# A change to a kernel

A Trainium2 kernel in raw Bass. Each change is traced through the code before it is run; then its result is given, and at the end why.

## The inputs

The reference program's inputs, by name, type and shape:

~~~text
L0_attn_x: float32 [2, 2048, 128]
L0_attn_wq1: float32 [64, 64]
L0_attn_bq1: float32 [64]
L0_attn_wk1: float32 [64, 64]
L0_attn_bk1: float32 [64]
L0_attn_wv1: float32 [64, 64]
L0_attn_bv1: float32 [64]
L0_attn_wo1: float32 [64, 64]
L0_attn_bo1: float32 [64]
L0_attn_wq2: float32 [64, 64]
L0_attn_bq2: float32 [64]
L0_attn_wk2: float32 [64, 64]
L0_attn_bk2: float32 [64]
L0_attn_wv2: float32 [64, 64]
L0_attn_bv2: float32 [64]
L0_attn_wo2: float32 [64, 64]
L0_attn_bo2: float32 [64]
L0_attn_g1: float32 [64]
L0_attn_be1: float32 [64]
L0_attn_g2: float32 [64]
L0_attn_be2: float32 [64]
L0_attn_w_ff1: float32 [512, 128]
L0_attn_b_ff1: float32 [512]
L0_attn_w_ff2: float32 [128, 512]
L0_attn_b_ff2: float32 [128]
L0_attn_g_ff: float32 [128]
L0_attn_be_ff: float32 [128]
L0_ffn_wg: float32 [32, 128]
L0_ffn_w1: float32 [32, 128, 128]
L0_ffn_w2: float32 [32, 128, 128]
L0_ffn_w3: float32 [32, 128, 128]
L0_ffn_sw1: float32 [128, 128]
L0_ffn_sw2: float32 [128, 128]
L0_ffn_sw3: float32 [128, 128]
L1_attn_in_proj_w: float32 [644, 128]
L1_attn_out_proj_w: float32 [128, 256]
L1_attn_A_log: float32 [4]
L1_attn_dt_bias: float32 [4]
L1_attn_Dparam: float32 [4]
L1_attn_ln_w: float32 [256]
L1_attn_ln_b: float32 [256]
L1_attn_ni_w: float32 [128]
L1_attn_ni_b: float32 [128]
L1_attn_no_w: float32 [128]
L1_attn_no_b: float32 [128]
L1_ffn_Wp1: float32 [128, 128]
L1_ffn_bp1: float32 [128]
L1_ffn_Wp2: float32 [128, 8]
L1_ffn_bp2: float32 [8]
L1_ffn_W1: float32 [8, 128, 256]
L1_ffn_b1: float32 [8, 256]
L1_ffn_W2: float32 [8, 256, 128]
L1_ffn_b2: float32 [8, 128]
L1_ffn_Wo: float32 [128, 128]
L1_ffn_bo: float32 [128]
~~~

## The kernel

This version passes the check below. Parts that the changes do not touch are left out, as marked.

~~~python
from contextlib import ExitStack
import concourse.bass as bass
import numpy as np
from concourse import mybir
ALU = mybir.AluOpType
ACT = mybir.ActivationFunctionType
F32 = mybir.dt.float32
BF16 = mybir.dt.bfloat16
X_AX = mybir.AxisListType.X
XY_AX = mybir.AxisListType.XY
P = 128
B, S, D = 2, 2048, 128
N = B * S
NT = N // P
NB = N // 512
TB = NT // NB
H, DK, DH = 8, 8, 64
# ... lines 18 to 26 left out
KROWS = 6 * DK
MAXROWS = 6 * DK
TCH = S // P
STEPS = 2 * TCH
DFF = 512
CHUNKS = 2 * TCH
EXPS, AHEAD = 64, -6
RANK_UNIT, RANK_EXP = 5, 21
RANK_CHUNK = CHUNKS * (RANK_UNIT + 1) + AHEAD + (RANK_EXP + 1) // 2 - 1
E, NG, KTOP, GTOP = 32, 8, 4, 4
CAP = int(1.25 * N * KTOP / E)
# ... lines 38 to 45 left out
GATE_GROUPS = NT // 8
# ... lines 47 to 49 left out
def bank_of(u, e):
    return (EXPS * u + e) % 3
# ... lines 52 to 54 left out
        self.eng, self.sem, self.n, self.base = eng, sem, 0, 0
# ... lines 56 to 80 left out
def after(eng, sem, count):
    if not isinstance(count, int) or count > 0:
        eng.wait_ge(sem, count)
def build(nc, a, out):
    x_v = a["x"].rearrange("b (t p) d -> p (b t) d", p=P)
    out_v = out.rearrange("b (t p) d -> p (b t) d", p=P)
    with ExitStack() as ctx:
        def sb(name, shape, dt=F32):
            return ctx.enter_context(nc.sbuf_tensor(name, shape, dt))
        def sem(name):
            return ctx.enter_context(nc.semaphore(name))
# ... lines 92 to 99 stand in the diff
        bt_d = dram("bt_d", (DS, N))
        ct_d = dram("ct_d", (DS, N))
        lda_d = dram("lda_d", (N, NH1))
        y_d = dram("y_d", (N, DI))
        xe_d = dram("xe_d", (E * CAP, D))
        oe_d = dram("oe_d", (E * CAP + 1, D))
        o_d = dram("o_d", (2, G, 2 * DK, N))
        rl_d = dram("rl_d", (G, N))
        PS = ctx.enter_context(nc.psum_tensor("PS", [P, 8, 512], F32))
        PTF = PS[:, 7, :]
        X = sb("X", [P, NT, D])
# ... lines 111 to 120 left out
        S0 = sb("S0", [P, NT, D])
        VP = sb("VP", [P, NT, P])
        XNT = sb("XNT", [P, N])
        YM = sb("YM", [P, NT, D])
        ews = sb("ews", [P, 4, 3, P])
        EW = [ews[:, i, :, :] for i in range(4)]
        SG = [sb(f"SG{i}", [P, 512]) for i in range(2)]
        HH = [sb(f"HH{i}", [P, 512]) for i in range(2)]
        onesq = sb("onesq", [P, P])
        io = sb("io", [P, E])
        EK = sb("EK", [P, NT, KTOP])
        WK = sb("WK", [P, NT, KTOP])
        ROW = sb("ROW", [P, NT, KTOP])
        ROWI = sb("ROWI", [P, NT, KTOP], mybir.dt.uint32)
# ... lines 135 to 137 left out
        gs = sb("gs", [P, 1, NT])
        gmx = sb("gmx", [P, NT, NG])
        top8 = sb("top8", [P, NT, 8])
        place8 = sb("place8", [P, NT, 8], mybir.dt.uint32)
        waq = sb("waq", [P, 6, TB, P])
        wa = [waq[:, i, :, :] for i in range(6)]
# ... lines 144 to 148 left out
        mvx = sb("mvx", [P, NT, 2])
        stacks = sb("stacks", [P, 8 * S], BF16)
        QS = [stacks[:, i * S:(i + 1) * S] for i in range(4)]
        KS = [stacks[:, (4 + i) * S:(5 + i) * S] for i in range(4)]
# ... lines 153 to 155 left out
        stack_f = stacks[:, :].bitcast(F32)
        gt = [probs[:, i * 1024:(i + 1) * 1024].rearrange("p (t e) -> p t e", e=E) for i in range(6)]
        beaten, rank = (stack_f[:, i * NT * NG:(i + 1) * NT * NG].rearrange("p (t g) -> p t g", g=NG) for i in range(2))
# ... lines 159 to 164 left out
        hots = [by_expert(XNT[:, k * NT * E:(k + 1) * NT * E]) for k in range(KTOP)]
        hot_t, place = (waq[:, i:i + 2, :, :].rearrange("p i t c -> p (i t c)").rearrange("p (t e) -> p t e", e=E) for i in (0, 4))
        gate_room = ews.rearrange("p e m c -> p (e m c)")
        taken, before = (gate_room[:, i:i + 512].bitcast(BF16) for i in (3 * P, 3 * P + 512))
# ... lines 169 to 176 left out
        ZX = [SG[0][:, :], SG[1][:, :], pb(8), pb(11)]
# ... lines 178 to 180 left out
        YS = stacks[:, :].bitcast(F32).rearrange("p (t c) -> p t c", c=DI)
        bs = [sb(f"bs{i}", [P, B, DS]) for i in range(2)]
        DT = sb("DT", [P, NT, NH1])
        dtt = sb("dtt", [P, 2, NT, NH1])
# ... lines 185 to 195 left out
        E2b = [by_head(wa[2 + i].rearrange("p t c -> p (t c)")[:, 0:256].bitcast(BF16)) for i in range(2)]
        XS = [probs[:, 1024:1536], probs[:, 1536:2048], SG[0][:, :], SG[1][:, :]]
        BS = [bs[0][:, :, :], bs[1][:, :, :]] + [probs[:, 4608 + i * B * DS:4608 + (i + 1) * B * DS].rearrange("p (b n) -> p b n", b=B) for i in range(2)]
        BCT = [HH[i // 2][:, i % 2 * 2 * P:(i % 2 + 1) * 2 * P] for i in range(4)]
# ... lines 200 to 223 left out
        GROUPS1 = NT // (2 * GP)
# ... lines 225 to 227 left out
        OE = SG
# ... lines 229 to 237 left out
        YTG = [wa[i].rearrange("p t c -> p (t c)") for i in range(GP)]
        RT = [wa[4], wa[5]]
        HF = [HH, SG]
# ... lines 241 to 244 left out
        ones_set = sem("ones_set")
        xz_ld = [sem(f"xz_ld{i}") for i in range(4)]
        var_ready, std_ready = sem("var_ready"), sem("std_ready")
        NBA = NB - 2
        xn_ready, xnT_ready, xnT_out = sem("xn_ready"), sem("xnT_ready"), sem("xnT_out")
        xct_st = sem("xct_st")
        nrm_ready, xc_ready = sem("nrm_ready"), sem("xc_ready")
# ... lines 252 to 258 stand in the diff
            sem(n) for n in ("vh_ready", "mxs_ready", "mx_done", "spl_ready", "mt_ld"))
        sc_ready, exp_done, pv_done, o_evac = (
            sem(n) for n in ("sc_ready", "exp_done", "pv_done", "o_evac"))
        oe_st = [sem("oe_st0"), sem("oe_st1")]
        at_ld = [sem("at_ld0"), sem("at_ld1")]
        at_sum, r_ready, y_ready, yT_ready, yT_out, f_ready, f_out, ff_ready, at_free = (
            sem(n) for n in ("at_sum", "r_ready", "y_ready", "yT_ready", "yT_out",
# ... lines 266 to 287 left out
        g_b, g_c = HH[0][:, 0:GT], HH[0][:, GT:2 * GT]
        g_dec = HH[1][:, 0:GT * NH1].rearrange("p (t h) -> p t h", h=NH1)
        g_h = wa[5].rearrange("p t c -> p (t c)")[:, 0:DI].rearrange("p (h q) -> p h q", h=NH1)
# ... lines 291 to 294 left out
        fac_ready, sh_ready, sh_gated, product, sh_projected, sh_out, sums_read = (
            sem(n) for n in ("fac_ready", "sh_ready", "sh_gated", "product", "sh_projected", "sh_out", "sums_read"))
        turned = fac_ready
        rT_ready, rT_out, fT_ready, fT_out = sh_ready, sh_gated, sh_projected, sh_out
# ... lines 299 to 308 left out
        cum_done = h_state
        ew_ld = [sem(f"ew_ld{i}") for i in range(4)]
        mh_ready, sg_done, hh_done, mo_ready, g_done, x1_done = (
            sem(n) for n in ("mh_ready", "sg_done", "hh_done", "mo_ready", "g_done", "x1_done"))
        zero_st, staged = sem("zero_st"), sem("staged")
        sc_st = [sem("sc_st0"), sem("sc_st1")]
        xt_ready, xt_out, oe_out = sem("xt_ready"), sem("xt_out"), sem("oe_out")
# ... lines 316 to 332 stand in the diff
        vp_ = VP.rearrange("p t c -> p (t c)")
        hz, hs = vp_[:, 0:512], vp_[0:2 * TCH, 512:512 + S]
        CONSTS0 = [(cst[:, :], "consts"), (hz, "hz"), (hs, "hs")]
        CONSTS = [(wsq[:, :, :], "wsq"), (bcol[:, :], "bcol"), (ones1[:, :], "ones"),
                  (onesq[:, :], "onesq")]
        LEVEL = [4, 5, 6, 0]
        CONSTS1 = [(win[:, :], "win"), (wp[:, :], "wp"), (wo1[:, :], "wo1"),
                   (r1[:, :], "r1"), (io1[:, :], "io1")]
        NCONST1 = len(CONSTS1) + 5
# ... lines 342 to 351 stand in the diff
            return affine[:, i, :].unsqueeze(1).broadcast_to([P, TB, P])
        block = ctx.enter_context(nc.Block())
        def load_weights(sp, e):
            sp.dma_start(EW[e % 4][:, :, :], a["ew"][e:e + 1].rearrange("o p m c -> (o p) m c")).then_inc(ew_ld[e % 4], 16)
        def load_tokens(sp, e):
            sp.dma_start(xe_in[e % 4], xe_d[e * CAP:(e + 1) * CAP, :].rearrange("(t p) d -> p t d", p=P)).then_inc(tile_ld[e % 4], 16)
        @block.sync
        def _(sp):
            def hold(sem_, count):
                after(sp, sem_, count)
                if not isinstance(count, int):
                    sp.sem_inc(passed, 1)
# ... lines 364 to 372 left out
            for dst, src in CONSTS0:
                sp.dma_start(dst, a[src]).then_inc(c0_ld, 16)
            sp.dma_start(io[:, :], a["io"].partition_broadcast(P)).then_inc(c0_ld, 16)
            for dst, src in CONSTS:
                sp.dma_start(dst, a[src]).then_inc(c_ld, 16)
            sp.dma_start(bvb[:, :], a["bv"].partition_broadcast(P)).then_inc(c_ld, 16)
            hold(ones_set, 5)
            for i in range(8):
                if i > 0:
                    half = slice(64 * (i % 2) + KROWS, 64 * (i % 2) + KROWS + 3)
                    sp.dma_start(KS[i // 2][half, :], KS[0][KROWS:KROWS + 3, :]).then_inc(qk_ld[i // 2], 16)
            hold(h_out, TCH // TB)
# ... lines 385 to 411 stand in the diff
                    row = o
                    for r in range(3):
                        n = 3 - r
                        q_src = ql_d[r, bass.ds(g * DK, DK), b * S:(b + 1) * S].unsqueeze(0).broadcast_to([n, DK, S])
                        sp.dma_start(QS[w][row:row + n * DK, :], q_src).then_inc(qk_ld[w], 16)
                        k_src = kl_d[0:n, bass.ds(g * DK, DK), b * S:(b + 1) * S]
                        sp.dma_start(KS[w][row:row + n * DK, :], k_src).then_inc(qk_ld[w], 16)
                        row += n * DK
            def store_half(u, g, b, half):
                hold(o_evac, 2 * u + half + 1)
                for jg in range(4):
                    col = b * S + half * 1024 + (jg % 2) * 512
# ... lines 424 to 426 left out
            def load_max(u, w, half, trip):
# ... lines 428 to 434 left out
                for o in (0, 64):
                    sp.dma_start(QS[w][o + KROWS:o + KROWS + 3, S // 2 * half:S // 2 * (half + 1)], mT[half][0:3 * TCH // 2, :]).then_inc(m_ld[w], 16)
# ... lines 437 to 442 left out
            def load_late():
                hold(c_ld, 16 * NCONST)
                hold(sh_out, NB)
                for dst, src in CONSTS_LATE:
                    sp.dma_start(dst, a[src]).then_inc(c_ld, 16)
# ... lines 448 to 450 left out
            def group(k, last=False, clear=False):
                for w in range(4):
# ... lines 453 to 467 left out
                    if last and w == 2:
                        for i in range(2):
                            hold(sc_st[i], 64 * NT // 2)
# ... lines 471 to 480 left out
            for j in range(NB):
                for odd in range(2):
                    sp.dma_start(LS[odd][G * j:G * j + G, :], o_d[odd, :, DK, j * 512:(j + 1) * 512]).then_inc(at_ld[0], 16)
# ... lines 484 to 487 left out
            def load_attn(j):
                c = slice(j * 512, (j + 1) * 512)
                for i in range(2):
                    sp.dma_start(AT[j % 2][i], o_d[i, :, 0:DK, c]).then_inc(at_ld[j % 2], 16)
                sp.dma_start(AT[j % 2][2], rl_d[:, c].unsqueeze(1).broadcast_to([G, DK, 512])).then_inc(at_ld[j % 2], 16)
# ... lines 493 to 504 left out
            def store_proj(j):
                hold(bct_out, j + 1)
                sp.dma_start(bt_d[:, j * 512:(j + 1) * 512], HH[j % 2][0:DS, :]).then_inc(bct_st, 16)
                sp.dma_start(ct_d[:, j * 512:(j + 1) * 512], HH[j % 2][DS:2 * DS, :]).then_inc(bct_st, 16)
# ... lines 509 to 556 left out
            for w in range(2):
                hold(zx_st[w], 32 * NT // 2)
# ... lines 559 to 571 left out
            with sp.If(sp.value_load(flag[:, :], min_val=0, max_val=1) > 0):
                sp.dma_start(lda_d.rearrange("(t p) h -> p t h", p=P), DT[:, :, :]).then_inc(lda_st, 16)
                hold(lda_st, 16)
                def clip_io(k):
                    hold(g_hc_done, k)
                    hold(g_mm, 2 * k)
                    for b in range(B):
                        tok = bass.ds(k * GT + b * S, GT)
# ... lines 580 to 585 left out
                    for b in range(B):
                        sp.dma_start(y_d[bass.ds(k * GT + b * S, GT), :].rearrange("t c -> (t c)").unsqueeze(0), g_y[b:b + 1, :]).then_inc(g_st, 16)
                repeat(sp, S // GT, clip_io)
                hold(g_st, 16 * B * S // GT)
                sp.dma_start(YS, y_d.rearrange("(t p) c -> p t c", p=P)).then_inc(g_st, 16)
                hold(g_st, 16 * B * S // GT + 16)
# ... lines 592 to 604 left out
        def _(v):
# ... lines 606 to 632 left out
            v.wait_ge(nrm_ready, NB)
            for j in range(NBA, NB):
                norm_x(j)
            v.wait_ge(id_ld, 32)
            v.wait_ge(c0_ld, 16 * NCONST0)
            def remainder(j):
                w = j % 2
                if j == 0:
# ... lines 641 to 647 stand in the diff
            def third(j):
                v.wait_ge(part1, j + 1)
                v.tensor_tensor(part(KPARTS, 2, j % 4), KREST[j % 2], part(KPARTS, 1, j % 4), ALU.subtract).then_inc(part2k, 1)
            L, SC, M, T1 = gt[0][:, :, :], gt[1][:, :, :], gt[2][:, :, :], gt[3][:, :, :]
            for h in range(2):
                v.wait_ge(lg_ready, h + 1)
                v.transpose(T1[:, 16 * h:16 * (h + 1), :].rearrange("p t e -> p (t e)"), PS[:, 2 + h, :]).then_inc(turned, 1)
            v.wait_ge(turned, 2)
            tok = lambda col: col.unsqueeze(2).broadcast_to([P, NT, E])
            s0 = gs[:, 0, :]
            link(v.tensor_reduce(s0, T1, X_AX, ALU.max))
            v.tensor_tensor(L, T1, tok(s0), ALU.subtract).then_inc(exp_in, 1)
# ... lines 660 to 667 left out
            for d in range(1, NG):
                first, second = slice(0, NG - d), slice(d, NG)
                link(v.tensor_tensor(beaten[:, :, first], GM[:, :, first], GM[:, :, second], ALU.is_ge))
                link(v.tensor_tensor(rank[:, :, second], rank[:, :, second], beaten[:, :, first], ALU.add))
                link(v.tensor_tensor(rank[:, :, first], rank[:, :, first], beaten[:, :, first], ALU.subtract))
            remainder(0)
            link(v.tensor_tensor(rank, rank, io[:, 0:NG].unsqueeze(1).broadcast_to([P, NT, NG]), ALU.subtract))
            link(v.tensor_scalar(rank, rank, GTOP - 0.5 - (NG - 1) + 64.0, 4.0, ALU.is_lt, ALU.mult))
            link(v.tensor_scalar(rank, rank, -2.0, None, ALU.add))
            keep = flat(rank).unsqueeze(2).broadcast_to([P, NT * NG, E // NG])
            g4 = lambda t: t.rearrange("p t (g q) -> p (t g) q", g=NG)
# ... lines 679 to 694 stand in the diff
                after(v, spl_ready, 2 * uu + half - 1)
                v.tensor_reduce(nmx[:, 0, tiles], mxp[:, tiles, :], X_AX, ALU.max, negate=True).then_inc(nmx_ready, 1)
            for uu in range(UNITS):
# ... lines 698 to 705 stand in the diff
                        negated(uu, 0)
            negated(UNITS - 1, 1)
            def expert_h(e, w):
                v.wait_ge(sg_done, e + 1)
                after(v, mo_ready, e - 1)
                halves = lambda t: t.rearrange("p (h c) -> p h c", h=2)
                v.tensor_tensor(halves(hhe[w % 2]), halves(sge[w % 2]), PS[:, 4:6, 0:CAP // 2], ALU.mult).then_inc(hh_done, 1)
# ... lines 713 to 717 left out
            def sum_weights():
# ... lines 719 to 723 left out
                link(v.tensor_tensor(WK[:, :, :], WK[:, :, :], s0.unsqueeze(2).broadcast_to([P, NT, KTOP]), ALU.mult))
# ... lines 725 to 732 left out
            def stats(src, groups, bn, agg):
                for t in range(groups):
                    ins = v.bn_stats(bn[:, t, :], src(t))
# ... lines 736 to 739 left out
            def apply(what, dst, src, groups, agg):
                v.wait_ge(std_ready, NORM[what])
                link(v.reciprocal(agg[:, 0:groups, 1:2], agg[:, 0:groups, 1:2]))
                for t in range(groups):
                    ins = v.tensor_scalar(dst(t), src(t), agg[:, t, 0:1], agg[:, t, 1:2], ALU.subtract, ALU.mult)
# ... lines 745 to 761 left out
            def ff_apply(j):
                link(apply(("ff", j), lambda t: wa[1][:, t, :], ff, TB, mvf))
                link(v.tensor_tensor(wa[1][:, :, :], wa[1][:, :, :], aff(0), ALU.mult))
                v.tensor_tensor(S0[:, TB * j:TB * j + TB, :], wa[1][:, :, :], aff(1), ALU.add).then_inc(at_free, 1)
# ... lines 766 to 823 left out
            t4 = lambda i: alog[:, i, :].unsqueeze(1).broadcast_to([P, NT, NH1])
# ... lines 825 to 831 left out
            v.tensor_tensor(q0, q0, b_(r_), ALU.subtract).then_inc(exp_in, 1)
# ... lines 833 to 907 left out
            with v.If(v.value_load(flag[:, :], min_val=0, max_val=1) > 0):
# ... lines 909 to 925 left out
                repeat(v, S // GT, clip_steps, cchain)
                v.wait_ge(g_st, 16 * B * S // GT + 16)
# ... lines 928 to 965 left out
            def normed(s):
                mb, o8 = mvB[s % 2], S2[:, 2 * GP * s:2 * GP * (s + 1), :]
                inverse(mb, ROOT[("b", s)])
                for t in range(2 * GP):
                    ins = v.tensor_scalar(o8[:, t, :], o8[:, t, :], mb[:, t, 0:1], mb[:, t, 1:2], ALU.subtract, ALU.mult)
# ... lines 971 to 985 left out
            for s in range(GROUPS1 + 2):
# ... lines 987 to 1001 left out
                elif s == GROUPS1:
                    gate_in(2 * s - 1)
                elif s > GROUPS1:
# ... lines 1005 to 1009 left out
        def _(act):
# ... lines 1011 to 1019 left out
            def turned_x(j):
                act.wait_ge(xnT_ready, j + 1)
                act.activation(XNT[:, j * 512:(j + 1) * 512], PS[:, j % 2, :], ACT.Copy).then_inc(xnT_out, 1)
# ... lines 1023 to 1034 left out
            def level_out(q):
                act.wait_ge(h_level, q + 1)
                for b in range(B):
                    ins = act.activation(XC[DH:P, b * S + q * 512:b * S + (q + 1) * 512], PS[b * DH:(b + 1) * DH, LEVEL[q], :], ACT.Copy)
                ins.then_inc(h_out, 1)
            act.wait_ge(exp_in, 1)
            act.activation(gt[1][:, :, :], gt[0][:, :, :], ACT.Exp).then_inc(exp_out, 1)
            act.wait_ge(h_state, 1)
            act.activation(hsb[:, :], PS[0:2 * TCH, 7, 0:P], ACT.Copy).then_inc(h_carried, 1)
            for q in range(TCH // TB):
                level_out(q)
# ... lines 1046 to 1053 stand in the diff
            def middle(j):
                act.wait_ge(rest, j + 1)
# ... lines 1056 to 1077 stand in the diff
                after(act, oe_st[half], 64 * u)
                act.activation(OE[half][:, :], OB, ACT.Copy).then_inc(o_evac, 1)
            def unit_exp(u, w, trip, final):
                freed = -3
                for e in range(EXPS):
                    need = (e - 2) // 4 - 1 if e < RING - 2 else (e - RING) // 4 + 1
                    if need > freed:
                        freed = need
                        after(act, pv_done, TCH * u + need)
                    act.wait_ge(sc_ready, EXPS * u + e + 1)
# ... lines 1088 to 1096 stand in the diff
                        act.activation(place.rearrange("p t e -> p (t e)"), MXB[RANK_CHUNK % 2].rearrange("p a c -> p (a c)"), ACT.Copy).then_inc(sums_read, 1)
                if final:
                    evac(u, 0, 1)
            def group_exp(k, last=False):
                for w in range(4):
                    unit_exp(4 * k + w, w, k, last and w == 3)
            act.wait_ge(xct_st, 16)
            for j in range(NB + 1):
# ... lines 1105 to 1112 stand in the diff
            for k in range(GROUPS):
                group_exp(k, k == GROUPS - 1)
            def turned(e, w):
                act.wait_ge(xt_ready, e + 1)
                after(act, mh_ready, e - 1)
                act.activation(xeT[w % 2], PS[:, 0:2, :].rearrange("p a c -> p (a c)")[:, 0:CAP], ACT.Copy).then_inc(xt_out, 1)
            def experts(k, last=False):
                for w in range(4):
# ... lines 1121 to 1125 left out
                    act.activation(sge[w % 2].rearrange("p (h c) -> p h c", h=2), PS[:, 2:4, 0:CAP // 2], ACT.Silu).then_inc(sg_done, 1)
# ... lines 1127 to 1131 left out
            def root(what, dst, src):
                act.wait_ge(var_ready, NORM[what])
                act.activation(dst, src, ACT.Sqrt, bias=EPS_COL).then_inc(std_ready, 1)
            def attn_turned(j):
                act.wait_ge(yT_ready, j + 1)
                act.activation(f_(wa[3]), PS[:, 1, :], ACT.Identity, scale=ATTN_G, bias=ATTN_B).then_inc(yT_out, 1)
# ... lines 1138 to 1149 left out
            def gate_y(j):
                act.wait_ge(y_sum, j + 1)
                act.activation(YM[:, TB * j:TB * j + TB, :], YM[:, TB * j:TB * j + TB, :], ACT.Silu).then_inc(g_done, 1)
# ... lines 1153 to 1165 left out
            def proj_in(j):
                act.wait_ge(xnT_ready, NB + j + 1)
                act.activation(XNT[:, j * 512:(j + 1) * 512], PS[:, 6, :], ACT.Copy).then_inc(xnT_out, 1)
# ... lines 1169 to 1171 left out
            def b_c_out(j):
                act.wait_ge(bct_ready, j + 1)
                after(act, bct_st, 32 * (j - 1))
                act.activation(HH[j % 2][:, :], PS[:, 6, :], ACT.Copy).then_inc(bct_out, 1)
            def b_dt_out(j):
                act.wait_ge(bd_ready, j + 1)
                tiles = PS[:, 4, 0:TB * (DS + NH1)].rearrange("p (t c) -> p t c", t=TB)
                for i in range(2):
                    after(act, b_st[i], 16 * j)
                    act.activation(bs[i][:, :, :], tiles[:, 2 * i:2 * i + 2, 0:DS], ACT.Copy)
                act.activation(DT[:, TB * j:TB * j + TB, :], tiles[:, :, DS:DS + NH1], ACT.Copy).then_inc(bd_out, 1)
            def z_x_out(j, half):
                for t in (2 * half, 2 * half + 1):
# ... lines 1185 to 1188 left out
                    act.activation(ZX[t][:, 0:DI], bank[:, 0:DI], ACT.Silu).then_inc(zx_out, 1)
                    act.activation(ZX[t][:, DI:2 * DI], bank[:, DI:2 * DI], ACT.Copy).then_inc(zx_out, 1)
# ... lines 1191 to 1257 left out
            def chunk_exps(c):
# ... lines 1259 to 1272 left out
                act.activation(DMb[w][:, :, 1:P], DM[:, :, 0:P - 1], ACT.Copy)
                act.activation(DMb[w][:, :, 0:1], DM[:, :, P - 1:P], ACT.Copy).then_inc(opb_ready, 1)
            def chunk_out(c):
                act.wait_ge(yc_ready, c + 1)
                act.activation(YS.rearrange("p (b c) n -> p b c n", b=B)[:, :, c:c + 1, :],
                               PS[:, 3:5, 0:DI].unsqueeze(2), ACT.Copy).then_inc(y_out, 1)
                act.wait_ge(c_done, c + 1)
                for b in range(B):
                    act.activation(VR[b * DS:b * DS + 1, :, :], PS[0:1, 5 + b, :].rearrange("p (h t) -> p h t", h=NH1), ACT.Copy).then_inc(vr_out, 1)
# ... lines 1282 to 1287 left out
            with act.If(act.value_load(flag[:, :], min_val=0, max_val=1) > 0):
                def clip_out(k):
                    act.wait_ge(g_ld, 8 * 16 * (k + 1))
                    act.activation(HH[1][:, 0:GT * NH1], HH[1][:, 0:GT * NH1], ACT.Exp).then_inc(g_dec_done, 1)
                    for i in range(2):
# ... lines 1293 to 1295 left out
                        act.activation(g_y[:, i * 2048:(i + 1) * 2048], PS[0:B, 0:4, :].rearrange("p a c -> p (a c)"), ACT.Copy).then_inc(g_y_out, 1)
                repeat(act, S // GT, clip_out)
            def turned_out(k):
                act.wait_ge(yT_ready, NB + k + 1)
                after(act, pr_ready, k - GP + 1)
                act.activation(YTG[k % GP], PS[:, k % 2, :], ACT.Copy).then_inc(yT_out, 1)
# ... lines 1302 to 1310 left out
            def silu(j):
                act.wait_ge(gin_ready, j + 1)
                xn = f_(XN2[:, TB * j:TB * (j + 1), :])
                act.activation(xn, xn, ACT.Silu).then_inc(g_ready, 1)
# ... lines 1315 to 1349 left out
        def _(pool):
# ... lines 1351 to 1353 left out
            pool.memset(KS[0][32:64, :], 1.0).then_inc(ones_set, 1)
            pool.wait_ge(ones_set, 5)
            pool.memset(zt[:, :], 0.0).then_inc(ones_set, 1)
            pool.wait_ge(ones_set, 6)
            pool.wait_ge(nrm_ready, NB)
            for j in range(NB):
                pool.wait_ge(xnT_out, j + 1)
# ... lines 1361 to 1366 stand in the diff
                after(pool, sh_projected, j - 1)
                pool.tensor_tensor(SHH[j % 2], SHG[j % 2], SHV[j % 2], ALU.mult).then_inc(product, 1)
            pool.wait_ge(v_out, NB)
            pool.wait_ge(c_ld, 16 * NCONST)
            def stage_rows(t, i, count, src, dst):
                pool.tensor_copy(rows_s[i][:, :].unsqueeze(1), ROWI[:, bass.ds(t, 1), :]).then_inc(staged, 1)
                pool.tensor_copy(dst, src).then_inc(staged, 1)
# ... lines 1374 to 1376 left out
            def largest(uu, half):
                tiles = slice(TCH // 2 * half, TCH // 2 * (half + 1))
                first, second = nmx[:, 0, tiles], nmx[:, 1, tiles]
                pool.wait_ge(nmx_ready, 2 * uu + half + 1)
                after(pool, mt_ld, 16 * (2 * uu + half - 1))
                plink(pool.tensor_copy(spl[:, half, 0, :], first))
                plink(pool.tensor_tensor(second, first, spl[:, half, 0, :], ALU.subtract))
                plink(pool.tensor_copy(spl[:, half, 1, :], second))
                pool.tensor_tensor(spl[:, half, 2, :], second, spl[:, half, 1, :], ALU.subtract).then_inc(spl_ready, 1)
            def values(u):
                w, g = u % 4, u // 2
                after(pool, pv_done, TCH * (u - 3))
                pool.tensor_tensor(VH[w][:, :, 0:DK], VP[:, (w % 2) * TCH:(w % 2 + 1) * TCH, g * DK:(g + 1) * DK],
                                   bvb[:, g * DK:(g + 1) * DK].unsqueeze(1).broadcast_to([P, TCH, DK]), ALU.add).then_inc(vh_ready, 1)
# ... lines 1391 to 1397 left out
                        if i + n:
                            pool.wait_ge(pv_done, TCH * (u - 3) + 2 * (KTOP * i + n))
                        if n == 1:
                            largest(u - 3 + i, 1 - i)
                        pool.indirect_dma_start(xe_d, bass.IndirectOffsetOnAxis(rows_s[i][:, n:n + 1], 0), xn_s[i][:, :], None,
                                                bounds_check=E * CAP - 1, oob_is_err=False).then_inc(sc_st[i], 16)
            rlink = plink
# ... lines 1405 to 1413 stand in the diff
                rlink(pool.tensor_copy(EK[:, :, :], place8[:, :, 0:KTOP]))
                rlink(pool.tensor_scalar(EK[:, :, :], EK[:, :, :], -64.0, None, ALU.add))
            def chosen(k):
                rlink(pool.tensor_tensor(hot_t, numbers, EK[:, :, k:k + 1].broadcast_to([P, NT, E]), ALU.subtract))
                rlink(pool.tensor_scalar(hots[k], hot_t, 0.0, None, ALU.is_equal))
            def chosen_any():
                rlink(pool.tensor_tensor(hot_t, hots[0], hots[1], ALU.add))
# ... lines 1421 to 1428 left out
            def fold(src, into):
                n = E // 2
                while n > 1:
                    rlink(pool.tensor_tensor(hot_t[:, :, 0:n], src[:, :, 0:n], src[:, :, n:2 * n], ALU.add))
                    src, n = hot_t, n // 2
# ... lines 1434 to 1439 left out
            def end_rows():
                kept_k, base, row = hot_t[:, :, 0:KTOP], hot_t[:, :, KTOP:2 * KTOP], ROW[:, :, :]
# ... lines 1442 to 1446 left out
                rlink(pool.tensor_scalar(kept_k, row, CAP + 0.5, None, ALU.is_lt))
                rlink(pool.tensor_tensor(WK[:, :, :], WK[:, :, :], kept_k, ALU.mult))
                rlink(pool.tensor_scalar(base, EK[:, :, :], float(CAP), float(64 * CAP - 1 - E * CAP), ALU.mult, ALU.add))
                rlink(pool.tensor_tensor(row, row, base, ALU.add))
                rlink(pool.tensor_tensor(row, row, kept_k, ALU.mult))
                rlink(pool.tensor_scalar(row, row, float(E * CAP), None, ALU.add))
                pool.tensor_copy(ROWI[:, :, :], row).then_inc(rows_done, 1)
# ... lines 1454 to 1461 left out
            def rows_step(n):
                if n < KTOP:
                    chosen(n)
                elif n == KTOP:
                    chosen_any()
                elif n <= KTOP + 2:
                    counted(n - KTOP - 1)
                elif 2 * RANK_UNIT + 2 <= n < 2 * RANK_UNIT + 2 + KTOP:
                    row_of(n - 2 * RANK_UNIT - 2)
                elif n == 2 * RANK_UNIT + 2 + KTOP:
# ... lines 1472 to 1485 left out
            for uu in range(UNITS - 3, UNITS):
                largest(uu, 1)
                if uu + 1 < UNITS:
                    largest(uu + 1, 0)
            for i in range(2):
                pool.wait_ge(sc_st[i], 64 * NT // 2)
                pool.wait_ge(oes_st[i], 16 * E // 2)
            pool.wait_ge(vh_ready, UNITS)
            for t in range(NT):
# ... lines 1495 to 1512 left out
        def _(pe):
# ... lines 1514 to 1523 left out
            def logits(j):
                pe.wait_ge(xnT_out, NB // 2 * (j + 1))
                half = XNT[:, j * 2048:(j + 1) * 2048].rearrange("d (t q r) -> d q t r", q=4, r=E)
# ... lines 1527 to 1560 left out
            def values(j):
                after(pe, v_out, j - 1)
                if j == 1:
                    pe.wait_ge(h_out, TCH // TB)
                for t in range(TB * j, TB * (j + 1)):
                    mm = pe.matmul(PS[:, 1 - j % 2, t % TB * P:(t % TB + 1) * P], XC[:, t * P:(t + 1) * P], wsq[:, 2, :], start=True, stop=True)
                mm.then_inc(v_ready, 1)
            for j in range(NB):
# ... lines 1569 to 1577 stand in the diff
                pe.wait_ge(product, j + 1)
                after(pe, sh_out, j - 1)
                for t in range(TB):
# ... lines 1581 to 1593 stand in the diff
                for h in range(2):
                    pe.matmul(MXB[RANK_CHUNK % 2][:, h, :], upto16, taken[:, h * 512:(h + 1) * 512], start=True, stop=False)
                    mm = pe.matmul(MXB[RANK_CHUNK % 2][:, h, :], ones16, before[:, h * 512:(h + 1) * 512], start=False, stop=True)
                mm.then_inc(lg_ready, 1)
            def max_scores(uu, n, w):
                if not (isinstance(uu, int) and CHUNKS * uu + n < 2):
                    pe.wait_ge(mx_done, CHUNKS * uu + n - 1)
                else:
                    pe.wait_ge(rest, NB - 1 + n)
                if CHUNKS * uu + n == RANK_CHUNK:
                    pe.wait_ge(sums_read, 1)
                for i in range(2):
                    o, key = 64 * i, 1024 * (n % 2) + 512 * i
                    mm = pe.matmul(MXB[n % 2][:, i, :], QS[w][o:o + MAXROWS, (n // 2) * P:(n // 2 + 1) * P], KS[w][o:o + MAXROWS, key:key + 512],
                                   start=True, stop=True)
                mm.then_inc(mxs_ready, 1)
            def weigh(u, pair, w, half):
                if half == 0:
                    pe.wait_ge(exp_done, EXPS * u + 4 * pair + 4)
                    if pair % (TCH // 2) == 0:
                        after(pe, o_evac, 2 * u + pair // (TCH // 2))
                c = 256 * half
                for odd in range(2):
                    kt = (2 * pair + odd) % TCH
                    for qb in range(2):
                        jg = 2 * odd + qb
                        at = (6 * (w % 2) + 4 * pair + jg) % RING * 512 + c
                        mm = pe.matmul(OB[32 * jg:32 * jg + 32, c:c + 256], VH[w][:, kt, :], probs[:, at:at + 256],
                                       start=(kt < 2 and half == 0), stop=(kt >= TCH - 2 and half == 1))
                if half == 1:
                    mm.then_inc(pv_done, 1)
            def max_chunk(m):
                u, n = divmod(m, CHUNKS)
                if n == 0:
# ... lines 1628 to 1634 stand in the diff
            pe.wait_ge(sh_out, NB)
            weighed, chunk = 0, CHUNKS + AHEAD
            for u in range(UNITS):
                w, final = u % 4, u == UNITS - 1
                for e in range(EXPS):
                    if e % (EXPS // 2) == 0:
                        pe.wait_ge(m_ld[w], 64 * (u // 4) + 32 * (e // (EXPS // 2) + 1))
                    after(pe, exp_done, EXPS * u + e - 2)
                    o, kt, q0 = 64 * (e % 2), e // 2 % TCH, e // 2 // TCH * 1024 + e % 2 * 512
                    pe.matmul(PS[:, bank_of(u, e), :], KS[w][o:o + KROWS + 3, kt * P:(kt + 1) * P], QS[w][o:o + KROWS + 3, q0:q0 + 512],
                              start=True, stop=True).then_inc(sc_ready, 1)
                    if u == RANK_UNIT and e == RANK_EXP:
                        ranks()
                    elif u == RANK_UNIT and e == RANK_EXP + 1:
                        pass
                    elif chunk < min(CHUNKS * UNITS, CHUNKS * (u + 1) + AHEAD + CHUNKS * (e + 1) // EXPS):
                        max_chunk(chunk)
# ... lines 1652 to 1661 stand in the diff
            pe.wait_ge(mx_done, CHUNKS * UNITS)
            def turn_tokens(e, w, trip):
                pe.wait_ge(tile_ld[w], 16 * (trip + 1))
                after(pe, xt_out, e)
                for t in range(CAP // P):
                    mm = pe.transpose(PS[:, t // TB, (t % TB) * P:(t % TB + 1) * P], xe_in[w][:, t, :], ident[:, :])
                mm.then_inc(xt_ready, 1)
            def expert_out(e, w):
                pe.wait_ge(hh_done, e + 1)
                after(pe, oe_out, e)
                for t in range(CAP // P):
                    o = PS[:, 6, t * P:(t + 1) * P] if t < TB else PTF[:, 0:P]
                    mm = pe.matmul(o, hhe[w % 2][:, t * P:(t + 1) * P], EW[w][:, 2, :], start=True, stop=True)
                mm.then_inc(mo_ready, 1)
            def experts(k, last=False):
                for w in range(4):
# ... lines 1678 to 1683 left out
                    for m in range(2):
                        for h in range(2):
                            mm = pe.matmul(PS[:, 2 + 2 * m + h, 0:CAP // 2], EW[w][:, m, :], xeT[w % 2][:, h * CAP // 2:(h + 1) * CAP // 2], start=True, stop=True)
# ... lines 1687 to 1698 left out
            each = lambda row: row.unsqueeze(1).broadcast_to([1, TB, P])
# ... lines 1700 to 1715 left out
            def ff_in(j, half):
                pe.wait_ge(yT_out, j + 1)
                for f in (2 * half, 2 * half + 1):
                    after(pe, f_out, 4 * j + f - 1)
                    pe.matmul(PS[:, 2 + f % 2, :], wff1[:, f * P:(f + 1) * P], f_(wa[3]), start=True, stop=True).then_inc(f_ready, 1)
            def ff_out(j):
                after(pe, at_free, j)
                pe.matmul(PTF, ident[:, :], f_(wa[3]), start=True, stop=False)
# ... lines 1724 to 1754 left out
            def router_in():
                pe.wait_ge(xnT_out, 2 * NB)
                pe.wait_ge(f_out, 4 * NB)
                pe.matmul(PS[:, 2, 256:256 + B], wp[:, 0:P], XNT.rearrange("p (b s) -> p b s", b=B)[:, :, S - 1], start=True, stop=True).then_inc(a1_ready, 1)
# ... lines 1759 to 1772 left out
            def z_x(j, half):
                for t in (2 * half, 2 * half + 1):
                    if t == 1:
                        pe.wait_ge(bd_out, j + 1)
                    elif t > 1:
# ... lines 1778 to 1877 left out
            pe.wait_ge(zx_out, 2 * NT)
# ... lines 1879 to 1887 left out
            with pe.If(pe.value_load(flag[:, :], min_val=0, max_val=1) > 0):
# ... lines 1889 to 1896 left out
                repeat(pe, S // GT, clip_mm)
                pe.wait_ge(g_y_out, 2 * S // GT)
# ... lines 1899 to 1914 left out
            def hidden(m):
                after(pe, fh_out, 2 * m)
                for f in range(2):
                    pe.matmul(PS[:, 4 + f, :], SW1[m // (NB // B)][:, f * P:(f + 1) * P], XNT[:, m * 512:(m + 1) * 512], start=True, stop=True).then_inc(fh_ready, 1)
# ... lines 1919 to 1946 left out
def holt_constants():
    al, be = np.float64(ALPHA), np.float64(BETA)
# ... lines 1949 to 1953 left out
    level = np.zeros((P, P))
    for t in range(P):
        for s in range(t + 1):
            level[s, t] = (pw[t - s] @ g)[0]
# ... lines 1958 to 1970 left out
    return level, end, states.reshape(P, 2 * TCH * TCH), carried.reshape(2 * TCH, TCH * P)
_OUTS = [((2, 2048, 128), 'float32')]
def layout(x):
    f = np.float32
    g = lambda n: np.asarray(x[n])
    def pair(name, transpose=True):
# ... lines 1977 to 1981 left out
    level, end, states, carried = holt_constants()
    wi = g("L1_attn_in_proj_w")
    tri = np.triu(np.ones((P, P)))
    d = {
        "x": g("L0_attn_x"),
        "ident": np.eye(P, dtype=f),
        "consts": np.concatenate([level, end, tri, np.repeat(np.eye(B), DS, axis=0), 1 - tri], axis=1).astype(f),
        "hz": states.astype(f),
        "hs": carried.astype(f),
        "wsq": np.stack([pair("wq"), pair("wk"), pair("wv"), pair("wo")], axis=1),
# ... lines 1992 to 2028 left out
~~~

## The check

Each version is built for the chip and then run in the instruction-level simulator with its race detector on. The run must end, and the outputs must be finite and agree with the reference within bounds. A version can fail by a data race, a semaphore race, a deadlock, NaN or inf, wrong values, a read of memory that it has not written, or a refusal by the build. The simulator fills memory that was never written with NaN and refuses most reads of bytes that still belong to an earlier tile.

## Change 1, to the kernel above

~~~diff
--- before.py
+++ after.py
@@ -92,8 +92,8 @@
         def dram(name, shape, dt=F32):
             return nc.dram_tensor(name, shape, dt, kind="Internal").ap()
         xct_d = dram("xct_d", (P, N))
-        ql_d = dram("ql_d", (3, P, N), BF16)
-        kl_d = dram("kl_d", (3, P, N), BF16)
+        qkl_d = dram("qkl_d", (6, P, N), BF16)
+        ql_d, kl_d = qkl_d[0:3], qkl_d[3:6]
         zs_d = dram("zs_d", (N, DI))
         xs_d = dram("xs_d", (N, DI))
         b_d = dram("b_d", (N, DS))
@@ -252,7 +252,7 @@
         h_state, h_out = sem("h_state"), sem("h_out")
         qk_ready, v_ready, v_out, part0, rest, part1, part2, part2k = (
             sem(n) for n in ("qk_ready", "v_ready", "v_out", "part0", "rest", "part1", "part2", "part2k"))
-        ql_st, kl_st = sem("ql_st"), sem("kl_st")
+        qkl_st = sem("qkl_st")
         qk_ld = [sem(f"qk_ld{i}") for i in range(4)]
         m_ld = [sem(f"m_ld{i}") for i in range(4)]
         vh_ready, mxs_ready, mx_done, spl_ready, mt_ld = (
@@ -316,17 +316,16 @@
         oes_st = [sem("oes_st0"), sem("oes_st1")]
         ga_ld = [sem("ga_ld0"), sem("ga_ld1")]
         rl_st, y_sum = sem("rl_st"), sem("y_sum")
-        QREST, KREST = ([wa[n].rearrange("p t c -> p (t c)"), wa[n + 3].rearrange("p t c -> p (t c)")] for n in (1, 2))
+        QREST, KREST = ([t[:, :] for t in room] for room in (HH, SG))
         XC = YM.rearrange("p t c -> p (t c)")
         XN_B = S0.rearrange("p (b t) d -> p b t d", b=B)
-        halves16 = [t.bitcast(BF16) for t in (HH[0][:, :], HH[1][:, :], SG[0][:, :], SG[1][:, :],
-                                              wa[0].rearrange("p t c -> p (t c)"), wa[3].rearrange("p t c -> p (t c)"))]
         ews_flat = ews.rearrange("p e m c -> p (e m c)")
         aff_flat = affine.rearrange("p i c -> p (i c)")
         SHG = [ews_flat[:, 3 * P + i * 512:3 * P + (i + 1) * 512] for i in range(2)]
         SHV = [aff_flat[:, i * 512:(i + 1) * 512] for i in range(2)]
+        waq16 = waq.rearrange("p i t c -> p (i t c)").bitcast(BF16)
         SHH = [wff[:, i * 512:(i + 1) * 512] for i in range(2)]
-        QPARTS, KPARTS = halves16[0:3], halves16[3:6]
+        QPARTS, KPARTS = 0, 3
         MXB = [PS[:, 4:6, :], PS[:, 6:8, :]]
         OB = PS[:, 3, :]
         YB = [wa[2], wa[4]]
@@ -342,10 +341,12 @@
         CONSTS_LATE = [(wff1[:, :], "wff1"), (wff2[:, :, :], "wff2")] + CONSTS1[1:]
         NCONST0, NCONST = len(CONSTS0) + 1, len(CONSTS) + 1
         NLATE = NCONST + len(CONSTS_LATE) + 3
+        def parts_of(w):
+            return waq16[:, w * 3072:(w + 1) * 3072] if w < 2 else stacks[:, S + (w - 2) * 3072:S + (w - 1) * 3072]
+        def shared_bank(j):
+            return 2 if j == 0 else 0
         def part(parts, level, w):
-            if w < 2:
-                return parts[level][:, w * 512:(w + 1) * 512]
-            return QS[1 + level][:, ((parts is KPARTS) * 2 + w - 2) * 512:((parts is KPARTS) * 2 + w - 1) * 512]
+            return parts_of(w)[:, (parts + level) * 512:(parts + level + 1) * 512]
         def f_(t):
             return t.rearrange("p t c -> p (t c)")
         def aff(i):
@@ -385,27 +386,26 @@
             hold(xc_ready, NB)
             sp.dma_start(xct_d, XC).then_inc(xct_st, 16)
             def store_parts(j):
-                hold(part2k, j + 1)
+                if j < NB // 2:
+                    hold(part2k, j + 1)
                 hold(part2, j + 1)
-                for parts, src, stored in ((ql_d, QPARTS, ql_st), (kl_d, KPARTS, kl_st)):
-                    hold(stored, 48 * j)
-                    for lv in range(3):
-                        sp.dma_start(parts[lv, :, j * 512:(j + 1) * 512], part(src, lv, j % 4)).then_inc(stored, 16)
-            def load_first_queries():
-                hold(ql_st, 48 * NB // 2)
+                hold(qkl_st, 16 * j)
+                sp.dma_start(qkl_d[:, :, j * 512:(j + 1) * 512].rearrange("l p c -> p l c"), parts_of(j % 4).rearrange("p (l c) -> p l c", l=6)).then_inc(qkl_st, 16)
+            def load_first():
+                hold(qkl_st, 16 * NB // 2)
                 for o in (0, 64):
                     row = o
                     for r in range(3):
                         n = 3 - r
                         sp.dma_start(QS[0][row:row + n * DK, :], ql_d[r, 0:DK, 0:S].unsqueeze(0).broadcast_to([n, DK, S])).then_inc(qk_ld[0], 16)
+                        sp.dma_start(KS[0][row:row + n * DK, :], kl_d[0:n, 0:DK, 0:S]).then_inc(qk_ld[0], 16)
                         row += n * DK
             for j in range(NB // 2):
                 store_parts(j)
-            load_first_queries()
+            load_first()
             for j in range(NB // 2, NB):
                 store_parts(j)
-            hold(ql_st, 48 * NB)
-            hold(kl_st, 48 * NB)
+            hold(qkl_st, 16 * NB)
             def load_unit(u, g, b, w):
                 hold(pv_done, TCH * (u - 3))
                 for o in (0, 64):
@@ -641,7 +641,7 @@
                     v.wait_ge(c_ld, 16 * NCONST)
                 v.wait_ge(part0, j + 1)
                 after(v, part2, j - 1)
-                after(v, part2k, j - 1)
+                after(v, part2k, min(j - 1, NB // 2))
                 for n, (left, parts) in enumerate(((QREST, QPARTS), (KREST, KPARTS))):
                     ins = v.scalar_tensor_tensor(left[w], PS[:, 4 + 2 * w + n, :], bcol[:, n:n + 1], part(parts, 0, j % 4), ALU.add, ALU.subtract)
                 ins.then_inc(rest, 1)
@@ -679,16 +679,16 @@
             remainder(1)
             link(v.tensor_tensor(g4(M), g4(SC), keep, ALU.min))
             for j in range(2, NB):
-                third(j - 2)
-                if j < 4:
-                    for t in range(NT // 2 * (j - 2), NT // 2 * (j - 1)):
+                if j < NB // 2 + 2:
+                    third(j - 2)
+                if j in (NB - 3, NB - 2):
+                    for t in range(NT // 2 * (j - NB + 3), NT // 2 * (j - NB + 4)):
                         ins = v.max(top8[:, t, :], M[:, t, :])
                     link(ins)
-                else:
-                    for t in range(NT // 4 * (j - 4), NT // 4 * (j - 3)):
-                        v.max_index(place8[:, t, :], top8[:, t, :], M[:, t, :])
                 remainder(j)
-            third(NB - 2)
+            for t in range(NT):
+                ins = v.max_index(place8[:, t, :], top8[:, t, :], M[:, t, :])
+            ins.then_inc(part2k, 1)
             def negated(uu, half):
                 tiles = slice(TCH // 2 * half, TCH // 2 * (half + 1))
                 v.wait_ge(mx_done, CHUNKS * uu + CHUNKS // 2 * (half + 1))
@@ -698,8 +698,6 @@
                 for n in range(CHUNKS):
                     v.wait_ge(mxs_ready, CHUNKS * uu + n + 1)
                     v.tensor_reduce(mxp[:, n // 2, n % 2:n % 2 + 1], MXB[n % 2].rearrange("p a c -> p (a c)"), X_AX, ALU.max).then_inc(mx_done, 1)
-                    if n == 0 and uu == 0:
-                        third(NB - 1)
                     if n == 0 and uu > 0:
                         negated(uu - 1, 1)
                     if n == CHUNKS // 2:
@@ -1046,8 +1044,7 @@
             act.wait_ge(c_ld, 16 * NCONST)
             def lead(j):
                 act.wait_ge(qk_ready, j + 1)
-                after(act, ql_st, 48 * (j - 3))
-                after(act, kl_st, 48 * (j - 3))
+                after(act, qkl_st, 16 * (j - 3))
                 for n, parts in enumerate((QPARTS, KPARTS)):
                     ins = act.activation(part(parts, 0, j % 4), PS[:, 4 + 2 * (j % 2) + n, :], ACT.Identity, bias=bcol[:, n:n + 1])
                 ins.then_inc(part0, 1)
@@ -1056,22 +1053,12 @@
                 for left, parts in ((QREST, QPARTS), (KREST, KPARTS)):
                     ins = act.activation(part(parts, 1, j % 4), left[j % 2], ACT.Copy)
                 ins.then_inc(part1, 1)
-            def load_first_keys():
-                act.wait_ge(kl_st, 48 * NB // 2)
-                for o in (0, 64):
-                    row = o
-                    for r in range(3):
-                        n = 3 - r
-                        act.dma_start(KS[0][row:row + n * DK, :], kl_d[0:n, 0:DK, 0:S]).then_inc(qk_ld[0], 16)
-                        row += n * DK
             for j in range(NB):
                 lead(j)
                 if j > 0:
                     middle(j - 1)
                 act.wait_ge(v_ready, j + 1)
                 act.activation(VP[:, TB * j:TB * (j + 1), :], PS[:, 1 - j % 2, :].rearrange("p (t c) -> p t c", c=P), ACT.Copy).then_inc(v_out, 1)
-                if j == NB - 2:
-                    load_first_keys()
             middle(NB - 1)
             def evac(u, trip_halves, half):
                 act.wait_ge(pv_done, TCH * u + TCH // 2 * (half + 1))
@@ -1088,9 +1075,9 @@
                     at = (6 * (w % 2) + e) % RING * 512
                     act.activation(probs[:, at:at + 512], PS[:, bank_of(u, e), :], ACT.Exp,
                                    scale=float(1.0 / np.sqrt(np.float32(DK)))).then_inc(exp_done, 1)
-                    if e == 2 and u > 0:
+                    if e == 4 and u > 0:
                         evac(u - 1, 0, 1)
-                    if e == 35:
+                    if e == 36:
                         evac(u, 0, 0)
                     if u == RANK_UNIT and e == RANK_EXP:
                         act.wait_ge(lg_ready, 3)
@@ -1105,8 +1092,8 @@
                 if j < NB:
                     act.wait_ge(sh_ready, j + 1)
                     after(act, product, j - 1)
-                    act.activation(SHG[j % 2], PS[:, 0, :], ACT.Silu)
-                    act.activation(SHV[j % 2], PS[:, 1, :], ACT.Copy).then_inc(sh_gated, 1)
+                    act.activation(SHG[j % 2], PS[:, shared_bank(j), :], ACT.Silu)
+                    act.activation(SHV[j % 2], PS[:, shared_bank(j) + 1, :], ACT.Copy).then_inc(sh_gated, 1)
                 if j > 0:
                     act.wait_ge(sh_projected, j)
                     act.activation(YM[:, TB * (j - 1):TB * j, :], PS[:, 2 + (j - 1) % 2, :].rearrange("p (t d) -> p t d", d=D), ACT.Copy).then_inc(sh_out, 1)
@@ -1361,6 +1348,8 @@
                 pool.tensor_copy(XC[0:DH, j * 512:(j + 1) * 512], XNT[0:DH, j * 512:(j + 1) * 512]).then_inc(xc_ready, 1)
             for j in range(NB):
                 pool.wait_ge(part1, j + 1)
+                if j >= NB // 2:
+                    pool.tensor_tensor(part(KPARTS, 2, j % 4), KREST[j % 2], part(KPARTS, 1, j % 4), ALU.subtract)
                 pool.tensor_tensor(part(QPARTS, 2, j % 4), QREST[j % 2], part(QPARTS, 1, j % 4), ALU.subtract).then_inc(part2, 1)
             def gated_product(j):
                 pool.wait_ge(sh_gated, j + 1)
@@ -1405,9 +1394,8 @@
             tokens = lambda col: col.unsqueeze(2).broadcast_to([P, NT, E])
             numbers = io[:, :].unsqueeze(1).broadcast_to([P, NT, E])
             def begin_rows():
-                pool.wait_ge(part2k, NB)
-                pool.wait_ge(ql_st, 48 * NB)
-                pool.wait_ge(kl_st, 48 * NB)
+                pool.wait_ge(part2k, NB // 2 + 1)
+                pool.wait_ge(qkl_st, 16 * NB)
                 rlink(pool.tensor_copy(upto16, TRI))
                 rlink(pool.tensor_copy(ones16, onesq[:, :]))
                 rlink(pool.tensor_copy(WK[:, :, :], top8[:, :, 0:KTOP]))
@@ -1569,9 +1557,11 @@
                 qk(j)
                 values(j)
             def shared_in(j, n):
-                if n == 0:
-                    after(pe, sh_gated, j)
-                mm = pe.matmul(PS[:, n, :], EW[0][:, n, :], XNT[:, j * 512:(j + 1) * 512], start=True, stop=True)
+                if n == 0 and j > 1:
+                    pe.wait_ge(sh_gated, j)
+                if n == 0 and j == 1:
+                    pe.wait_ge(v_out, NB)
+                mm = pe.matmul(PS[:, shared_bank(j) + n, :], EW[0][:, n, :], XNT[:, j * 512:(j + 1) * 512], start=True, stop=True)
                 if n == 1:
                     mm.then_inc(sh_ready, 1)
             def shared_project(j):
@@ -1581,13 +1571,15 @@
                     mm = pe.matmul(PS[:, 2 + j % 2, t * P:(t + 1) * P], SHH[j % 2][:, t * P:(t + 1) * P], EW[0][:, 2, :], start=True, stop=True)
                 mm.then_inc(sh_projected, 1)
             def shared(m):
-                j, step = divmod(m, 3)
-                if step < 2 and j < NB:
-                    shared_in(j, step)
-                elif step == 2 and 0 < j < NB:
-                    shared_project(j - 1)
+                j, step = divmod(m - 1, 4)
+                if m == 0:
+                    shared_project(0)
                 elif m == CHUNKS + AHEAD - 1:
                     shared_project(NB - 1)
+                elif step < 2:
+                    shared_in(j + 2, step)
+                elif step == 2:
+                    shared_project(j + 1)
             def ranks():
                 pe.wait_ge(cum_done, 2)
                 pe.wait_ge(mx_done, RANK_CHUNK - 1)
@@ -1628,7 +1620,9 @@
                     pe.wait_ge(qk_ld[u % 4], 192 * (u // 4 + 1) + (32 if u % 4 else 16))
                 max_scores(u, n, u % 4)
             pe.wait_ge(ew_ld[0], 16)
-            pe.wait_ge(v_out, NB)
+            for j in range(2):
+                for n in range(2):
+                    shared_in(j, n)
             for m in range(CHUNKS + AHEAD):
                 max_chunk(m)
                 shared(m)
@@ -1652,10 +1646,11 @@
                         chunk += 1
                     if e == 1:
                         pe.wait_ge(vh_ready, u + 1)
-                    wu, pair = divmod(weighed // 2, TCH)
-                    if e % 2 == 1 and EXPS * wu + 4 * pair + 4 <= EXPS * u + e:
-                        weigh(wu, pair, wu % 4, weighed % 2)
-                        weighed += 1
+                    for turns in range({5: 0, 7: 2}.get(e % (EXPS // 2), e % 2)):
+                        wu, pair = divmod(weighed // 2, TCH)
+                        if EXPS * wu + 4 * pair + 4 <= EXPS * u + e:
+                            weigh(wu, pair, wu % 4, weighed % 2)
+                            weighed += 1
             for m in range(weighed, 2 * TCH * UNITS):
                 weigh(UNITS - 1, m // 2 % TCH, 3, m % 2)
             pe.wait_ge(exp_done, EXPS * UNITS)
~~~

### Trace

1. Hunks in diff order.
 - `qkl_d` (6,P,N) replaces `ql_d`/`kl_d`, which become slices of it.
 - Semaphore `qkl_st` replaces `ql_st`/`kl_st`.
 - `QREST`/`KREST` move from `wa[1,4,2,5]` to `HH`/`SG`; the part buffers move into all of `waq` (slots 0, 1) and `stacks` columns 2048..8191 (slots 2, 3). `shared_bank` is added.
 - SP stores one 6-level DMA per block; `load_first` takes over the key loads.
 - `remainder` caps its `part2k` wait.
 - DVE runs `third` only for blocks 0..3, with `max` at j=5,6 and `max_index` after the loop.
 - ACT `lead` waits on `qkl_st` and loses its key DMAs; evacuations move to e==4 and e==36; the shared expert reads `shared_bank`.
 - Pool computes the K level 2 for j>=4; `begin_rows` waits `part2k` 5.
 - PE issues shared inputs 0 and 1 early, renumbers the rest, and reshapes the `weigh` turns.

2. Part layout. `waq` holds 6*4*128 = 3072 fp32 = 6144 bf16, so slots 0 and 1 are 0..3071 and 3072..6143, exactly full. Slot 2 is stacks 2048..5119 and slot 3 is 5120..8191, i.e. QS[1]..QS[3]; QS[0] and KS[0] stay untouched. `(parts + level) * 512` with QPARTS=0 and KPARTS=3 orders q0..q2,k0..k2, which is the order of `qkl_d[0:3], qkl_d[3:6]`. Both DMA sides are [128,6,512] bf16, with partitions in dim 0 on the SBUF side. Shapes agree.

3. Can a slot be overwritten before its store? `lead(j)` waits `16 * (j - 3)`: j=4 waits 16 (store 0), j=7 waits 64 (store 3). Levels 1 and 2 follow level 0 through `rest` and `part1`. Each store holds `qkl_st` at 16*j, so only one is in flight, and no intermediate engine count can satisfy a wait: per the Trainium skill's DMA page only the full 16 means landed, and that is what every wait uses.

4. Does the store see every level? For j<4 it holds `part2k` j+1 (DVE K level 2) and `part2` j+1 (Pool Q level 2). For j>=4 Pool issues K level 2 first, then Q level 2 with `.then_inc(part2, 1)`. Could the increment fire with the K write still running? Both instructions cover the same partitions, and the skill's GPSIMD page has each core finish its share of N before N+1 and completion wait for all eight cores. The hazard named there is reading another core's partitions; the reader here is a DMA behind the semaphore. Operands are SBUF only, as in the Q subtraction.

5. Reuse of KREST. `remainder(j)` writes KREST[j%2], last used by block j-2. j=2 waits part2>=1, part2k>=1 (`third(0)` ran just before). j=5 waits part2k min(4,4)=4; `third(3)` runs at j=5 before it. j=6 waits part2>=5, covering Pool's K read of block 4; j=7 waits part2>=6, part2k 4. ACT's reads precede `part1`, which Pool waited for.

6. Does the chain stall? `third(j-2)` at j=2..5 yields stores 0..3; `lead(4)` needs store 0, hence `third(0)`, issued before `remainder(4)` needs `part0` 5. `lead(7)` needs store 3, hence `third(3)` at j=5. `middle(j-1)` follows `lead(j)`, so `part1` arrives in time. No cycle.

7. Top-8. j=NB-3=5 handles t 0..15 and j=6 handles 16..31, each ending with `link(ins)`; then 32 `max_index`. The last one raises `part2k` to 5, as `begin_rows` expects. M lies in probs[2048:3072], ring slots 4 and 5: might unit 0's exponentials overwrite it first? They need `sc_ready`, whose scores need `m_ld[0]`; those come from `spl`, from `nmx_ready`, from DVE's `negated`, which follows `max_index`. Ordered.

8. `load_first`. It holds 64, covering tokens 0..2047 of Q and K. `beaten`/`rank` sit in QS[0] columns 0..1023; their last read (`keep` in M) precedes `third(0)`, so stores order it. `qk_ld[0]` gets 12*16 plus the ones copy, 208, as PE waits. Key rows 0..47 and 64..111 avoid the ones rows 48..50. The removed ACT wait went with the removed DMAs.

9. HH and SG reuse. `OE = SG`: ACT writes SG[0] at u=0, e=36. Pool's read of KREST[0] for block 6 precedes `part2`, and Pool's later `spl_ready` and `vh_ready` lead to the scores and `weigh` that this evacuation awaits. Other users of `waq` and HH lie partly in left-out lines; nothing printed shows a conflict.

10. Shared banks. `shared_in(0)` writes banks 2, 3 with no PSUM wait of its own. Their last printed contents are the logits, read by DVE `v.transpose(... PS[:, 2 + h, :])`. Has PE waited past that? `qk` is left out, but its banks 4..7 are read by `remainder`, which DVE issues after the transposes, and a qk reusing a bank needs `rest`. For any direct proof after qk: `shared_in(1)` comes later, so it does not help; the link rests on that unseen `rest` wait. `shared_in(1)` waits `v_out` 8, freeing banks 0, 1. `shared_in(2)` waits `sh_gated` 2, later ones j.

11. Sequence over 26 values of m: m=0 projects 0; m=1,2 input 2; m=3 project 1; m=21,22 input 7; m=23 project 6; m=24 nothing; m=25 project 7. Every block occurs once. Project 0 writes bank 2 only after `product` 1, which follows ACT's read; project 1 writes bank 3 after `product` 2. Project 2 (m=7) waits `sh_out` 1. ACT at j=1 waits `sh_projected` 1, given at m=0; input 4 (m=9) needs `sh_gated` 4, hence `sh_projected` 2 from m=3. Does project 0 at m=0 block something it needs? `product` 1 needs only `sh_ready` 1, ACT past `middle(7)`, and Pool past the part loop; none needs later PE work. Pool's call site of `gated_product` is left out.

12. Weigh turns. e%32==5 gives 0, 7 gives 2. Pair 0: both halves at e=7 (4 <= 7); pair 1 at 9, 11; pair 7 at 33, 35; pair 8 both at 39; pair 14 at 61, 63; pair 15 at e=1, 3 of the next unit. The last unit's pair 15 falls to the final loop.

13. Does the move deadlock? ACT after e=4 waits `pv_done` 16u, issued at PE e=3. PE at e=7 needs `exp_done` 64u+5, reached before the evacuation, then `o_evac` 2u. After e=36 ACT waits 16u+8, issued at PE e=35; PE at e=39 needs 64u+37, met by e=36 itself, then `o_evac` 2u+1. The ring, twelve 512-wide slots by the `gt` layout, needs 16u at e=6 and 16u+1 at e=12, from PE e=7. Bank 3 is restarted only after `o_evac`.

14. Weighing: no printed line breaks. The riskiest new access is `shared_in(0)` into banks 2 and 3, closed by `product` on the reuse side and, on the entry side, by PE's earlier dependence on DVE through `rest`. The forecast is a pass, with left-out users of `waq` and the Pool call order as the remaining doubt.

Verdict before the run: it passes the check (chance of passing: 85 in 100).

### Result

The version passed the check. It also gave the right result on a Trainium2 chip.

## Why change 1 passed

A near version failed with a semaphore race:

~~~text
SemaphoreRace: Activation (I-6749) waits for semaphore $128 qkl_st >= 16, which can be met by SP (I-81) (incremented it to 16) and also by SP (I-84) (incremented it to 32): on hardware the wait may pass after either.
~~~

From that version to this one:

~~~diff
--- before.py
+++ after.py
@@ -390,4 +390,5 @@
                     hold(part2k, j + 1)
                 hold(part2, j + 1)
+                hold(qkl_st, 16 * j)
                 sp.dma_start(qkl_d[:, :, j * 512:(j + 1) * 512].rearrange("l p c -> p l c"), parts_of(j % 4).rearrange("p (l c) -> p l c", l=6)).then_inc(qkl_st, 16)
             def load_first():
~~~

The easiest break is the shared count `qkl_st`. Each block's store adds 16, and ACT's `lead(4)` waits for 16 before it rewrites slot 0, which store 0 reads. `hold(qkl_st, 16 * j)` makes SP wait for store j-1's full increment before it issues store j, so one store is in flight and 16 can only mean store 0.

The near version lacks exactly that line. For store 1, its `part2k` and `part2` holds do not depend on store 0 having landed, so stores 0 and 1 can be in flight together. Its message names two increments, I-81 to 16 and I-84 to 32, that can meet ACT's wait; they are likely stores 0 and 1.

The rule is on the Trainium skill's DMA page: a DMA's 16 is the sum of engine completions, and two DMAs in flight on one semaphore can fill the count before the first has landed. The message says the same: "on hardware the wait may pass after either". An early pass would let ACT overwrite slot 0 while store 0 still reads it; that damage on a chip was not run. This version's chip run gave the right result.

The kernel before the change kept blocks apart with `hold(stored, 48 * j)`.

The trace in hindsight. Step 3 decided it: "only one is in flight".

Step 10 is false in "the link rests on that unseen `rest` wait". A printed chain exists: PE's `values(3)` waits `v_out` 2, ACT raises that after `middle(0)`, which waits `rest` 1, and DVE's `remainder(0)` follows `v.wait_ge(turned, 2)`, past both transposes of banks 2 and 3.

Step 11 is false in "needs only `sh_ready` 1, ACT past `middle(7)`, and Pool past the part loop": ACT also passes `act.wait_ge(xct_st, 16)`, whose store SP issues before the parts, so no cycle follows.

Steps 9 and 11 left other `waq` and `HH` users and the `gated_product` call order on unprinted lines; step 13 inferred the ring size. The pass settles these for the simulator's check.

To carry over. When several DMA stores are merged onto one semaphore that another engine waits on by count, one sound way is to issue each store which a wait does not count only after that wait has passed, or after the full increments that the wait counts have arrived.
